# Second attention layer: Q and K projections computed from split float32r weights and activations, with two semaphores merged away to make room

A Trainium2 kernel in raw Bass, reviewed for correctness before it was run.

## The reference

~~~python
import numpy as np
import jax
import jax.numpy as jnp
def _softmax(x, axis=-1):
    return jax.nn.softmax(x, axis=axis)
def _gelu(x):
    return jax.nn.gelu(x, approximate=True)
def _silu(x):
    return jax.nn.silu(x)
def _sigmoid(x):
    return jax.nn.sigmoid(x)
def _layernorm(x, axis=-1, eps=1e-05):
    m = jnp.mean(x, axis=axis, keepdims=True)
    v = jnp.var(x, axis=axis, keepdims=True)
    return (x - m) / jnp.sqrt(v + eps)
def _scatter_add(tgt, idx, src, axis=0):
    return tgt.at[idx].add(src)
def _segment_sum(src, seg, n):
    return jax.ops.segment_sum(src, seg, n)
kernel_name = 'mk_hybrid_d1_jaxref_r8_3efc69'
def setup_inputs(seed: int=0):
    np.random.seed(seed)
    _w = jnp.asarray
    def _L0_attn_a_setup():
        import jax, jax.numpy as jnp
        import numpy as np
        BASE_FREQUENCY = 10000.0
        LRP = 17
        MIN_L = 1.0 - LRP / 100.0
        SDT_L = (BASE_FREQUENCY - MIN_L * BASE_FREQUENCY) * 2.0
        ARM_ATTENTION = 2.0
        HEADS_DIM = 64
        def _nrope(xs, base, angle_range):
            N, T, d = xs.shape
            half = d // 2
            inv_freq = base ** (-jnp.arange(half, dtype=jnp.float32) / half)
            pos = jnp.arange(T, dtype=jnp.float32)
            scale = angle_range / jnp.maximum(T - 1, 1)
            ang = pos[:, None] * inv_freq[None, :] * scale
            cos, sin = (jnp.cos(ang), jnp.sin(ang))
            x1, x2 = (xs[..., :half], xs[..., half:])
            return jnp.concatenate([x1 * cos - x2 * sin, x1 * sin + x2 * cos], axis=-1)
        key = jax.random.key(seed)
        ks = jax.random.split(key, 9)
        B, T, E = (4, 128, 128)
        x = jax.random.normal(ks[0], (B, T, E), dtype=jnp.float32)
        def w(k):
            return jax.random.normal(k, (E, E), dtype=jnp.float32) * 0.02
        z = jnp.zeros((E,), dtype=jnp.float32)
        return {'x': x, 'Wq': w(ks[1]), 'bq': z, 'Wk': w(ks[2]), 'bk': z, 'Wv': w(ks[3]), 'bv': z, 'Wo': w(ks[4]), 'bo': z, 'nrope_freq': jnp.zeros((1,), dtype=jnp.float32)}
    _L0_attn_a_in = _L0_attn_a_setup()
    def _L0_attn_b_setup():
        import jax, jax.numpy as jnp
        import numpy as np
        import math
        HIDDEN = 128
        HEADS = 16
        HEAD = HIDDEN // HEADS
        B, N = (2, 256)
        NEG_INF = -10000.0
        key = jax.random.key(seed)
        k1, k2, k3, k4, k5 = jax.random.split(key, 5)
        s = 1.0 / math.sqrt(HIDDEN)
        return {'encodings': jax.random.normal(k1, (B, N, HIDDEN), dtype=jnp.float32), 'attn_w': jax.random.uniform(k2, (3 * HIDDEN, HIDDEN), minval=-s, maxval=s, dtype=jnp.float32), 'attn_b': jax.random.uniform(k3, (3 * HIDDEN,), minval=-s, maxval=s, dtype=jnp.float32), 'out_w': jax.random.uniform(k4, (HIDDEN, HIDDEN), minval=-s, maxval=s, dtype=jnp.float32), 'out_b': jax.random.uniform(k5, (HIDDEN,), minval=-s, maxval=s, dtype=jnp.float32)}
    _L0_attn_b_in = _L0_attn_b_setup()
    def _L0_ffn_setup():
        import jax, jax.numpy as jnp
        import numpy as np
        D_IN, D_HID = (128, 512)
        def _ternary(key, shape):
            return jax.random.randint(key, shape, -1, 2).astype(jnp.float32)
        def _tlin(x, w, s):
            return jnp.einsum('bsi,oi->bso', x, w) * s
        key = jax.random.key(seed)
        ks = jax.random.split(key, 12)
        inv = lambda fan: 1.0 / np.sqrt(fan).astype(np.float32)
        return {'x': jax.random.normal(ks[0], (4, 256, D_IN), dtype=jnp.float32), 'w1_w': _ternary(ks[1], (D_HID, D_IN)), 'w1_s': jax.random.uniform(ks[2], (D_HID,), dtype=jnp.float32) * inv(D_IN), 'w2_w': _ternary(ks[3], (D_HID, D_IN)), 'w2_s': jax.random.uniform(ks[4], (D_HID,), dtype=jnp.float32) * inv(D_IN), 'h1_w': _ternary(ks[5], (D_HID, D_HID)), 'h1_s': jax.random.uniform(ks[6], (D_HID,), dtype=jnp.float32) * inv(D_HID), 'h2_w': _ternary(ks[7], (D_HID, D_HID)), 'h2_s': jax.random.uniform(ks[8], (D_HID,), dtype=jnp.float32) * inv(D_HID), 'w3_w': _ternary(ks[9], (D_IN, D_HID)), 'w3_s': jax.random.uniform(ks[10], (D_IN,), dtype=jnp.float32) * inv(D_HID)}
    _L0_ffn_in = _L0_ffn_setup()
    _d = {'L0_attn_a_x': _L0_attn_a_in['x'], 'L0_attn_a_Wq': _L0_attn_a_in['Wq'], 'L0_attn_a_bq': _L0_attn_a_in['bq'], 'L0_attn_a_Wk': _L0_attn_a_in['Wk'], 'L0_attn_a_bk': _L0_attn_a_in['bk'], 'L0_attn_a_Wv': _L0_attn_a_in['Wv'], 'L0_attn_a_bv': _L0_attn_a_in['bv'], 'L0_attn_a_Wo': _L0_attn_a_in['Wo'], 'L0_attn_a_bo': _L0_attn_a_in['bo'], 'L0_attn_a_nrope_freq': _L0_attn_a_in['nrope_freq'], 'L0_attn_b_attn_w': _L0_attn_b_in['attn_w'], 'L0_attn_b_attn_b': _L0_attn_b_in['attn_b'], 'L0_attn_b_out_w': _L0_attn_b_in['out_w'], 'L0_attn_b_out_b': _L0_attn_b_in['out_b'], 'L0_ffn_w1_w': _L0_ffn_in['w1_w'], 'L0_ffn_w1_s': _L0_ffn_in['w1_s'], 'L0_ffn_w2_w': _L0_ffn_in['w2_w'], 'L0_ffn_w2_s': _L0_ffn_in['w2_s'], 'L0_ffn_h1_w': _L0_ffn_in['h1_w'], 'L0_ffn_h1_s': _L0_ffn_in['h1_s'], 'L0_ffn_h2_w': _L0_ffn_in['h2_w'], 'L0_ffn_h2_s': _L0_ffn_in['h2_s'], 'L0_ffn_w3_w': _L0_ffn_in['w3_w'], 'L0_ffn_w3_s': _L0_ffn_in['w3_s']}
    _x0 = _d['L0_attn_a_x']
    _d['L0_attn_a_x'] = jax.random.normal(jax.random.fold_in(jax.random.key(seed), 1), (16, 256, 128), dtype=_x0.dtype)
    del _x0
    return _d
def reference(L0_attn_a_x, L0_attn_a_Wq, L0_attn_a_bq, L0_attn_a_Wk, L0_attn_a_bk, L0_attn_a_Wv, L0_attn_a_bv, L0_attn_a_Wo, L0_attn_a_bo, L0_attn_a_nrope_freq, L0_attn_b_attn_w, L0_attn_b_attn_b, L0_attn_b_out_w, L0_attn_b_out_b, L0_ffn_w1_w, L0_ffn_w1_s, L0_ffn_w2_w, L0_ffn_w2_s, L0_ffn_h1_w, L0_ffn_h1_s, L0_ffn_h2_w, L0_ffn_h2_s, L0_ffn_w3_w, L0_ffn_w3_s):
    def _L0_attn_a_ref(x, Wq, bq, Wk, bk, Wv, bv, Wo, bo, nrope_freq):
        import jax, jax.numpy as jnp
        import numpy as np
        BASE_FREQUENCY = 10000.0
        LRP = 17
        MIN_L = 1.0 - LRP / 100.0
        SDT_L = (BASE_FREQUENCY - MIN_L * BASE_FREQUENCY) * 2.0
        ARM_ATTENTION = 2.0
        HEADS_DIM = 64
        def _nrope(xs, base, angle_range):
            N, T, d = xs.shape
            half = d // 2
            inv_freq = base ** (-jnp.arange(half, dtype=jnp.float32) / half)
            pos = jnp.arange(T, dtype=jnp.float32)
            scale = angle_range / jnp.maximum(T - 1, 1)
            ang = pos[:, None] * inv_freq[None, :] * scale
            cos, sin = (jnp.cos(ang), jnp.sin(ang))
            x1, x2 = (xs[..., :half], xs[..., half:])
            return jnp.concatenate([x1 * cos - x2 * sin, x1 * sin + x2 * cos], axis=-1)
        B, T, E = x.shape
        HD = HEADS_DIM
        H = E // HD
        half = HD // 2
        q = (x @ Wq + bq).reshape(B, T, H, HD).transpose(0, 2, 1, 3)
        k = (x @ Wk + bk).reshape(B, T, H, HD).transpose(0, 2, 1, 3)
        v = (x @ Wv + bv).reshape(B, T, H, HD).transpose(0, 2, 1, 3)
        q_content, q_spatial = (q[..., :half], q[..., half:])
        k_content, k_spatial = (k[..., :half], k[..., half:])
        base = jax.nn.sigmoid(nrope_freq[0]) * SDT_L + MIN_L * BASE_FREQUENCY
        rng = ARM_ATTENTION * jnp.pi
        q_spatial = _nrope(q_spatial.reshape(B * H, T, half), base, rng).reshape(B, H, T, half)
        k_spatial = _nrope(k_spatial.reshape(B * H, T, half), base, rng).reshape(B, H, T, half)
        q = jnp.concatenate([q_content, q_spatial], axis=-1)
        k = jnp.concatenate([k_content, k_spatial], axis=-1)
        score = jnp.einsum('bhqd,bhkd->bhqk', q, k) / jnp.sqrt(jnp.float32(HD))
        attn = jax.nn.softmax(score, axis=-1)
        out = jnp.einsum('bhqk,bhkd->bhqd', attn, v)
        out = out.transpose(0, 2, 1, 3).reshape(B, T, E)
        return out @ Wo + bo
    def _L0_attn_b_ref(encodings, attn_w, attn_b, out_w, out_b):
        import jax, jax.numpy as jnp
        import numpy as np
        import math
        HIDDEN = 128
        HEADS = 16
        HEAD = HIDDEN // HEADS
        B, N = (2, 256)
        NEG_INF = -10000.0
        b, n, _ = encodings.shape
        qkv = encodings @ attn_w.T + attn_b
        qkv = qkv.reshape(b, n, HEADS, 3 * HEAD).transpose(0, 2, 1, 3)
        q, k, v = jnp.split(qkv, 3, axis=-1)
        mask = jnp.arange(n)[:, None] <= jnp.arange(n)[None, :]
        scores = jnp.einsum('bhki,bhqi->bhkq', k, q) / math.sqrt(HEAD)
        scores = jnp.where(mask, scores, NEG_INF)
        probs = jax.nn.softmax(scores, axis=2)
        combined = jnp.einsum('bhkq,bhkl->bhql', probs, v)
        out = combined.transpose(0, 2, 1, 3).reshape(b, n, HIDDEN)
        return out @ out_w.T + out_b
    def _L0_ffn_ref(x, w1_w, w1_s, w2_w, w2_s, h1_w, h1_s, h2_w, h2_s, w3_w, w3_s):
        import jax, jax.numpy as jnp
        import numpy as np
        D_IN, D_HID = (128, 512)
        def _ternary(key, shape):
            return jax.random.randint(key, shape, -1, 2).astype(jnp.float32)
        def _tlin(x, w, s):
            return jnp.einsum('bsi,oi->bso', x, w) * s
        h = jax.nn.silu(_tlin(x, w1_w, w1_s)) * _tlin(x, w2_w, w2_s)
        h = jax.nn.gelu(_tlin(h, h1_w, h1_s), approximate=False)
        h = jax.nn.gelu(_tlin(h, h2_w, h2_s), approximate=False)
        return _tlin(h, w3_w, w3_s)
    x = L0_attn_a_x
    x = x + _L0_attn_a_ref(_layernorm(x, axis=-1), L0_attn_a_Wq, L0_attn_a_bq, L0_attn_a_Wk, L0_attn_a_bk, L0_attn_a_Wv, L0_attn_a_bv, L0_attn_a_Wo, L0_attn_a_bo, L0_attn_a_nrope_freq)
    x = x + _L0_ffn_ref(_layernorm(x, axis=-1), L0_ffn_w1_w, L0_ffn_w1_s, L0_ffn_w2_w, L0_ffn_w2_s, L0_ffn_h1_w, L0_ffn_h1_s, L0_ffn_h2_w, L0_ffn_h2_s, L0_ffn_w3_w, L0_ffn_w3_s)
    x = x + _L0_attn_b_ref(_layernorm(x, axis=-1), L0_attn_b_attn_w, L0_attn_b_attn_b, L0_attn_b_out_w, L0_attn_b_out_b)
    x = x + _L0_ffn_ref(_layernorm(x, axis=-1), L0_ffn_w1_w, L0_ffn_w1_s, L0_ffn_w2_w, L0_ffn_w2_s, L0_ffn_h1_w, L0_ffn_h1_s, L0_ffn_h2_w, L0_ffn_h2_s, L0_ffn_w3_w, L0_ffn_w3_s)
    return x
_drawn_inputs = setup_inputs
def setup_inputs(seed=0):
    import zlib
    import numpy as np
    out = dict(_drawn_inputs(seed))
    spreads = {'L0_attn_a_bq': (0.0, 0.1),
     'L0_attn_a_bk': (0.0, 0.1),
     'L0_attn_a_bv': (0.0, 0.1),
     'L0_attn_a_bo': (0.0, 0.1)}
    factors = {}
    for name, (base, spread) in spreads.items():
        noise = np.random.default_rng([zlib.crc32(name.encode()), seed]).standard_normal(out[name].shape)
        drawn = base * np.exp(spread * noise) if base else spread * noise
        out[name] = jnp.asarray(drawn.astype(out[name].dtype))
    for name, factor in factors.items():
        out[name] = (out[name] * factor).astype(out[name].dtype)
    return out
~~~

## The kernel before

This version passed the check below.

Parts that the change does not touch are left out, as marked.

~~~python
from contextlib import ExitStack
import concourse.bass as bass
import numpy as np
from concourse import mybir
F32 = mybir.dt.float32
F32R = mybir.dt.float32r
BF16 = mybir.dt.bfloat16
I32 = mybir.dt.int32
ALU = mybir.AluOpType
ACT = mybir.ActivationFunctionType
AX = mybir.AxisListType
P = 128
B, T, E = 16, 256, 128
SEQS = 2
TOK = SEQS * T
TILES = TOK // P
BLOCKS = B * T // TOK
HID = 512
KC = HID // P
WCOLS = 2 * HID + 2 * KC * HID + KC * E
HA, DA = 2, 64
HALF_A = DA // 2
BASE_FREQUENCY, MIN_L = 10000.0, 0.83
SDT_L = (BASE_FREQUENCY - MIN_L * BASE_FREQUENCY) * 2.0
ANGLE_STEP = 2.0 * np.pi / (T - 1)
BELOW_PI = 3.1415925
SCALE_A = DA**-0.5
HB, DB = 16, 8
GROUPS = 4
QUART = P // GROUPS
SCALE_B = DB**-0.5
MASKED = -1e30
EPS = 1e-5
COLS = {}
# ... lines 35 to 37 left out
N_COLS = sum(n for _, n in COLS.values())
ROWS = ("bv", "bo", "bv_b", "bo_b")
# ... lines 40 to 52 left out
def build(nc, io):
    ctx = ExitStack()
    with ctx:
        scope = [ctx]
        def sb(name, shape, dt=F32):
            return scope[-1].enter_context(nc.sbuf_tensor(name, shape, dt))
        def sem(name):
            return ctx.enter_context(nc.semaphore(name))
        banks5 = ctx.enter_context(nc.psum_tensor("banks5", [P, 5, 512], F32))
        banks = [banks5[:, i, :] for i in range(5)]
        banks3 = ctx.enter_context(nc.psum_tensor("banks3", [P, 3, 512], F32))
        X = sb("X", [P, B * T // P, E])
# ... lines 65 to 105 left out
        CONSTANTS = 5
# ... lines 107 to 172 left out
        LAST = BLOCKS - 1
        FIRST_BLOCK, SECOND_BLOCK = Block(0, 0), Block(0, 1)
        LAST_BLOCK = Block(BLOCKS // 2 - 1, 1)
# ... lines 176 to 185 left out
        SLOTS = QUART // DB
        q_dram = [nc.dram_tensor(f"b_q_dram{i}", (HB, SLOTS, DB, TOK), F32) for i in range(2)]
        k_dram = [nc.dram_tensor(f"b_k_dram{i}", (HB, SLOTS, DB, TOK), F32) for i in range(2)]
        o_dram = nc.dram_tensor("b_o_dram", (GROUPS, P, TOK), F32)
        inv_dram = nc.dram_tensor("b_inv_dram", (HB, TOK), F32)
# ... lines 191 to 195 left out
        def pool_b_constants(pool):
# ... lines 197 to 199 left out
            pool.wait_ge(s_cr, 1)
            nc.gpsimd.memset(constant_rows[0:1, 1, :], 1.0).then_inc(s_cr, 1)
            pool.wait_ge(s_cp, 2)
            nc.gpsimd.affine_select(out=ident_b[:, :], in_=ident_b[:, :], compare_op=ALU.not_equal, fill=1.0,
# ... lines 204 to 206 left out
        def sp_b_constants(sp):
            sp.dma_start(wB[:, :, :], io["wB"].rearrange("p (w e) -> p w e", e=E)).then_inc(s_wB, 16)
            sp.wait_ge(s_cr, 2)
            for i in range(2):
# ... lines 211 to 213 left out
        def attention_a(link):
            wA = sb("wA", [P, 5, E])
            W_CONTENT, W_SPATIAL, W_SWAPPED, WV, WO = range(5)
            C = sb("cosines", [P, T])
            S = sb("sines", [P, T])
# ... lines 219 to 244 left out
            s_tr = sem("a_rope_tables_ready")
            s_xT = sem("a_xnT_ready")
            s_wc = sem("a_content_product")
            s_ws = sem("a_spatial_product")
            s_wr = sem("a_swapped_product")
            s_v = sem("a_v_product")
            s_st = sem("a_rope_straight")
            s_tu = sem("a_rope_turned")
            s_ro = sem("a_rope_added")
            s_bc = sem("a_content_bias_scaled")
            s_co = sem("a_content_ready")
            s_mc = sem("a_content_rows_moved")
            s_ms = sem("a_spatial_rows_moved")
            s_vr = sem("a_v_ready")
            s_sc = sem("a_scores")
            s_nm = sem("a_negative_max")
            s_ex = sem("a_exponentials")
            s_in_ = sem("a_inverse_total")
            s_pt = [sem(f"a_probabilities_transposed{h}") for h in range(HA)]
# ... lines 264 to 283 left out
            UNITS = SEQS * HA
            MOVES = 2
            HALF_P = P // 2
# ... lines 287 to 295 left out
            def pool_tables(pool):
                nc.gpsimd.iota(posi[:, :], pattern=[[1, T]], base=0, channel_multiplier=0).then_inc(s_tab, 1)
                pool.wait_ge(s_cols, 16)
                pool.wait_ge(s_tabd, 3)
                nc.gpsimd.tensor_tensor(tcol[:, 3:4], tcol[:, 2:3], col("exponent"), ALU.pow).then_inc(s_tab, 1)
            def act_tables(act):
                act.wait_ge(s_cols, 16)
                nc.scalar.activation(tcol[:, 0:1], col("freq"), ACT.Exp, scale=-1.0).then_inc(s_taba, 1)
                act.wait_ge(s_tabd, 6)
                nc.scalar.activation(tab[1][:, :], tab[0][:, :], ACT.Sin).then_inc(s_taba, 1)
                nc.scalar.activation(tab[2][:, :], tab[3][:, :], ACT.Sin).then_inc(s_taba, 1)
            def dve_tables(dve):
                dve.wait_ge(s_cols, 16)
                nc.vector.tensor_tensor(b_content[:, :], col("b_content"), col("factor"), ALU.mult).then_inc(s_bc, 1)
                dve.wait_ge(s_taba, 1)
                nc.vector.tensor_scalar_add(tcol[:, 1:2], tcol[:, 0:1], 1.0).then_inc(s_tabd, 1)
                dve.wait_ge(s_tabd, 1)
                nc.vector.reciprocal(tcol[:, 4:5], tcol[:, 1:2]).then_inc(s_tabd, 1)
                dve.wait_ge(s_tabd, 2)
                nc.vector.tensor_scalar(tcol[:, 2:3], tcol[:, 4:5], SDT_L, MIN_L * BASE_FREQUENCY,
                                        ALU.mult, ALU.add).then_inc(s_tabd, 1)
            def dve_angles(dve):
                dve.wait_ge(s_tab, 2)
                nc.vector.tensor_copy(tab[1][:, :], posi[:, :]).then_inc(s_tabd, 1)
                dve.wait_ge(s_tabd, 4)
                nc.vector.tensor_scalar(tab[2][:, :], tab[1][:, :], tcol[:, 3:4], float(ANGLE_STEP / 2),
                                        ALU.mult, ALU.mult).then_inc(s_tabd, 1)
                dve.wait_ge(s_tabd, 5)
                nc.vector.tensor_scalar_min(tab[0][:, :], tab[2][:, :], BELOW_PI)
                nc.vector.tensor_scalar(tab[3][:, :], tab[2][:, :], -1.0, float(np.pi / 2),
                                        ALU.mult, ALU.add).then_inc(s_tabd, 1)
            def dve_products(dve):
                dve.wait_ge(s_taba, 3)
                dve.wait_ge(s_cols, 16)
                nc.vector.tensor_tensor(tab[0][:, :], tab[1][:, :], tab[2][:, :], ALU.mult).then_inc(s_tabd, 1)
                nc.vector.tensor_tensor(tab[3][:, :], tab[1][:, :], tab[1][:, :], ALU.mult).then_inc(s_tabd, 1)
                dve.wait_ge(s_tabd, 8)
                nc.vector.tensor_scalar(S[:, :], tab[0][:, :], col("sign"), 2.0, ALU.mult, ALU.mult).then_inc(s_tr, 1)
                nc.vector.tensor_scalar(tab[1][:, :], tab[3][:, :], col("factor"), -2.0,
                                        ALU.mult, ALU.mult).then_inc(s_tabd, 1)
                dve.wait_ge(s_tabd, 9)
                nc.vector.tensor_scalar_add(C[:, :], tab[1][:, :], col("factor")).then_inc(s_tr, 1)
            def pe_T(pe, n):
                wait(pe, s_vr, n.t)
                norm.pe(pe, n, misc)
            def pe_swapped(pe, n):
                pe.wait_ge(s_xT, n.t + 1)
                project(misc, wA[:, W_SWAPPED, :], xnT[n.odd][:, :]).then_inc(s_wr, 1)
            def pe_content(pe, n):
                wait(pe, s_co, n.t)
# ... lines 346 to 349 left out
            def pe_v(pe, n):
                pe.wait_ge(s_tu, n.t + 1)
                token_major(misc, xnT[n.odd][:, :], wA[:, WV, :]).then_inc(s_v, 1)
            def pe_scores(pe, b, s):
                if s == 0:
# ... lines 355 to 462 left out
            def pe_tail(pe, at, c):
                if (at, c) == ("first", 0):
                    pe.wait_ge(link["next"]["split_written"], 2)
                    pe_out(pe, LAST_BLOCK, o_bank, spatial_bank)
            def act_xT(act, n):
                act.wait_ge(norm.read, n.t + 1)
                nc.scalar.activation(xnT[n.odd][:, :], misc[:, :], ACT.Copy).then_inc(s_xT, 1)
            def act_content(act, n):
                act.wait_ge(s_wc, n.t + 1)
                wait(act, s_mc, 16 * MOVES * n.t)
                nc.scalar.activation(content[:, :], content_bank[:, :], ACT.Identity, bias=b_content[:, :],
                                     scale=col("factor")).then_inc(s_co, 1)
            def act_exp(act, b, s):
                act.wait_ge(s_nm, SEQS * b.t + s + 1)
# ... lines 477 to 484 left out
            def act_probT(act, b, s, h):
                act.wait_ge(s_pt[h], SEQS * b.t + s + 1)
                wait(act, s_pv, SEQS * b.t + s)
                nc.scalar.activation(probT[h][:, :, :], pT_bank[h][:, :].rearrange("p (k q) -> p k q", k=2),
                                     ACT.Copy).then_inc(s_pc[h], 1)
            def act_out(act, b):
                act.wait_ge(s_pv, SEQS * (b.t + 1))
                wait(act, s_y, b.t)
                nc.scalar.activation(oT[:, :], o_bank[:, :], ACT.Copy).then_inc(s_oc, 1)
            def act_body(act, b, before, one, two):
                n1, n2 = b.after(1), b.after(2)
# ... lines 496 to 510 left out
                if one:
                    act_exp(act, n1, 0)
                if two:
                    act_content(act, n2)
                if is_block(b, 0):
                    ffn["beside"]["act"](act, n2)
            def act_program(act):
                act_xT(act, FIRST_BLOCK)
                nc.scalar.preload_act_table(ACT.Exp)
                act.wait_ge(s_bc, 1)
                act_content(act, FIRST_BLOCK)
                act_xT(act, SECOND_BLOCK)
                ffn["beside"]["act"](act, FIRST_BLOCK)
                act_exp(act, FIRST_BLOCK, 0)
                act_content(act, SECOND_BLOCK)
                ffn["beside"]["act"](act, SECOND_BLOCK)
                act_body(act, FIRST_BLOCK, False, True, True)
                run_inner(act, act_body)
                nxt = link["next"]
# ... lines 530 to 543 left out
            def dve_swapped(dve, n):
                dve.wait_ge(s_wr, n.t + 1)
                wait(dve, s_ro, n.t)
                nc.vector.scalar_tensor_tensor(
                    out=as_seqs(turned[:, :]), in0=as_seqs(misc[:, :]), scalar=col("b_swapped"),
                    in1=S[:, :].unsqueeze(1).to_broadcast([P, SEQS, T]), op0=ALU.add, op1=ALU.mult).then_inc(s_tu, 1)
            def dve_spatial(dve, n):
                dve.wait_ge(s_ws, n.t + 1)
                wait(dve, s_ro, n.t)
                nc.vector.scalar_tensor_tensor(
                    out=as_seqs(straight[:, :]), in0=as_seqs(spatial_bank[:, :]), scalar=col("b_spatial"),
                    in1=C[:, :].unsqueeze(1).to_broadcast([P, SEQS, T]), op0=ALU.add, op1=ALU.mult).then_inc(s_st, 1)
            def dve_v(dve, n):
                dve.wait_ge(s_v, n.t + 1)
                nc.vector.tensor_tensor(v[n.odd][:, :, :], tiles_of(misc), row4("bv"), ALU.add).then_inc(s_vr, 1)
            def dve_max(dve, b, s):
                dve.wait_ge(s_sc, SEQS * b.t + s + 1)
                wait(dve, s_ex, UNITS * (b.t - 1) + HA * (s + 1))
                nc.vector.reduce_max(nm[s][:, :, :], score[:, :, :].rearrange("p h (q k) -> p h q k", q=2),
                                     AX.X, negate=True).then_inc(s_nm, 1)
            def dve_inverse(dve, b):
                dve.wait_ge(s_ex, UNITS * (b.t + 1))
# ... lines 566 to 654 left out
            def pool_body(pool, b, before, one, two):
                if two:
                    norm.pool(pool, b.after(2), True)
                    norm.pool_shift(pool, b.after(2))
                nc.gpsimd.tensor_tensor(xblk(b.t), xblk(b.t), row4("bo"), ALU.add).then_inc(s_bo, 1)
                if not two:
                    link["next"]["norm"].pool(pool, FIRST_BLOCK)
# ... lines 662 to 670 left out
            def pool_program(pool):
# ... lines 672 to 681 left out
                pool.wait_ge(s_nm, SEQS * BLOCKS)
                nc.gpsimd.tensor_tensor(xblk(LAST), xblk(LAST), row4("bo"), ALU.add).then_inc(s_bo, 1)
                nxt["norm"].pool(pool, b1)
                for c in range(KC):
# ... lines 686 to 690 left out
        GENERAL = ((0, 0), (0, 1), (1, 0))
        WHOLE = ((0, 0), (0, 1))
        def ffn_weights():
# ... lines 694 to 699 left out
            s_lo = sem("f_weights_lo")
            sc = sb("f_scales", [P, 2, KC])
            s_sc = sem("f_scales_ready")
            n = WCOLS // piece
            some = sb("f_lo_in_piece", [P, WCOLS // piece])
            some_row = sb("f_lo_in_row", [P, 1])
            ones = sb("f_ones", [P, 1])
            flag = sb("f_lo_anywhere", [1, 1], I32)
            s_sm = sem("f_lo_counted")
            s_cnt = sem("f_lo_summed")
            s_all = sem("f_lo_total")
            s_flag = sem("f_lo_flag_ready")
            def sp_piece(sp, b, fresh):
                if not fresh:
                    sp.wait_ge(s_lo, b.t - 1)
                sp.dma_start(stage[:, b.odd, :], io["wF"][:, bass.ds(piece * b.t, piece)]).then_inc(s_w[b.odd], 16)
            def act_piece(act, b):
                act.wait_ge(s_w[b.odd], 16 * (b.pair + 1))
                nc.scalar.activation(whi[:, bass.ds(piece * b.t, piece)], stage[:, b.odd, :], ACT.Copy).then_inc(s_hi, 1)
            def pool_piece(pool, b):
                at = bass.ds(piece * b.t, piece)
                pool.wait_ge(s_hi, b.t + 1)
                nc.gpsimd.tensor_tensor(wlo[:, at], stage[:, b.odd, :], whi[:, at].bitcast(F32),
                                        ALU.subtract).then_inc(s_lo, 1)
            def dve_piece(dve, b):
                dve.wait_ge(s_lo, b.t + 1)
                wait(dve, s_sm, b.t)
                unread = h_split[0][0][:, 0:2, :].rearrange("p k t -> p (k t)")[:, 0:piece]
                nc.vector.tensor_scalar(unread, wlo[:, bass.ds(piece * b.t, piece)].bitcast(F32), 0.0, None,
                                        ALU.not_equal, ALU.add, accum_out=some[:, bass.ds(b.t, 1)]).then_inc(s_sm, 1)
            def dve_scales(dve):
                dve.wait_ge(s_cols, 16)
                s1, s2 = COLS["s1"][0], COLS["s2"][0]
                nc.vector.tensor_scalar_mul(sc[:, 0, :], cols[:, s1:s1 + KC], 0.5).then_inc(s_sc, 1)
                dve.wait_ge(s_sc, 1)
                nc.vector.tensor_tensor(sc[:, 1, :], sc[:, 0, :], cols[:, s2:s2 + KC], ALU.mult).then_inc(s_sc, 1)
                nc.vector.memset(ones[:, :], 1.0).then_inc(s_sc, 1)
            def dve_total(dve):
                dve.wait_ge(s_sm, n)
                nc.vector.reduce_sum(some_row[:, :], some[:, :], AX.X).then_inc(s_cnt, 1)
            def dve_flag(dve):
                dve.wait_ge(s_all, 1)
                nc.vector.tensor_copy(flag[:, :], banks[1][0:1, 0:1]).then_inc(s_flag, 1)
            def pe_total(pe):
                pe.wait_ge(s_cnt, 1)
                pe.wait_ge(s_sc, 3)
                mm(banks[1][0:1, 0:1], some_row[:, :], ones[:, :]).then_inc(s_all, 1)
            ffn["beside"] = {"act": act_piece, "dve": dve_piece, "pool": pool_piece}
            ffn.update(flag=flag, s_flag=s_flag, whi=whi, wlo=wlo, s_lo=s_lo, n=n, sc=sc, s_sc=s_sc)
            at = 0
            for name, k, m in (("w1", 1, HID), ("w2", 1, HID), ("h1", KC, HID), ("h2", KC, HID), ("w3", KC, E)):
                ffn[name] = [w[:, at:at + k * m].rearrange("p (k m) -> p k m", k=k) for w in (whi, wlo)]
                at += k * m
            ffn.update(dve_total=dve_total, dve_flag=dve_flag, pe_total=pe_total, dve_scales=dve_scales, sp_piece=sp_piece)
        def feed_forward(layer, link):
            F = layer
# ... lines 756 to 761 left out
            GATES_BEHIND = ((0,), (1,), (), (2, 3))
# ... lines 763 to 966 left out
            def dve_glo(dve, b, c):
                dve.wait_ge(s_gf, 2 * KC * b.t + KC + c + 1)
                dve.wait_ge(s_ghi[c % 2], 4 * b.t + 2 + c // 2 + 1)
                nc.vector.tensor_tensor(g2lo[:, c, :], gf[c % 2][:, :], g2hi[:, c, :].bitcast(F32),
                                        ALU.subtract).then_inc(s_glo[c % 2], 1)
            def pool_hlo(pool, n, c):
                pool.wait_ge(s_hhi, KC * n.t + c + 1)
                pool.wait_ge(s_hf[c % 2], 2 * n.t + c // 2 + 1)
                nc.gpsimd.tensor_tensor(hlo[n.odd][:, c, :], hf[c % 2][:, :], hhi[n.odd][:, c, :].bitcast(F32),
                                        ALU.subtract).then_inc(s_hlo[c % 2], 1)
            def pool_glo(pool, b, second, c):
                hi, lo = (g2hi, g2lo) if second else (g1hi, g1lo)
                pool.wait_ge(s_gf, 2 * KC * b.t + KC * second + c + 1)
                pool.wait_ge(s_ghi[c % 2], 4 * b.t + 2 * second + c // 2 + 1)
                nc.gpsimd.tensor_tensor(lo[:, c, :], gf[c % 2][:, :], hi[:, c, :].bitcast(F32),
                                        ALU.subtract).then_inc(s_glo[c % 2], 1)
            def pool_body(pool, b, before, one, two):
                prev, nxt = link["prev"], link["next"]
# ... lines 985 to 1008 left out
                         act_tanh=act_tanh, act=act_program, act_tail=act_tail, dve_xlo=dve_xlo, dve_gate=dve_gate, dve_hlo=dve_hlo,
                         dve=dve_program, dve_tail=dve_tail, dve_down=dve_down, pool_hlo=pool_hlo, pool=pool_program)
        def attention_b(link):
            WQ, WK, WV, WO = range(4)
            REP = 2 * DB
            PAIRS, HALVES = 2, 2
            qs, ks = h_split
            va, prob = b_values, b_prob
            split = {k: sb(f"b_{k}", [P, TOK], F32R) for k in ("q_hi", "q_lo", "k_hi", "k_lo")}
            seg = sb("b_segment_max", [P, GROUPS, SEQS, GROUPS, 3])
            mx = [sb(f"b_max{i}", [P, SEQS, 2, GROUPS, PAIRS]) for i in range(HALVES)]
            nmT = [sb(f"b_negative_max{i}", [2 * GROUPS, TOK], F32R) for i in range(HALVES)]
            o_sb = sb("b_o", [P, GROUPS, TOK])
            oT = sb("b_oT", [P, TOK])
            DEN_COLS = HB * TOK // P
            den = sb("b_den", [P, DEN_COLS])
            den_inv = sb("b_den_inv", [P, DEN_COLS])
            inv = sb("b_inv", [P, TOK])
            oTn = sb("b_oTn", [P, TOK])
            misc = banks[0]
            first_pass = banks5[:, 1:5, :]
            second_pass = banks3[:, 0:2, :]
            second_spare = banks5[:, 1:3, :]
            o_bank = banks3[:, 2, :]
            norm = Norm("b")
            s_c = sem("b_buffers_filled")
            s_xT = sem("b_xnT_ready")
            s_q, s_k, s_v = sem("b_q_product"), sem("b_k_product"), sem("b_v_product")
            s_hi, s_lo, s_vr = sem("b_hi_ready"), sem("b_lo_ready"), sem("b_v_ready")
            s_st = [sem(f"b_rows_stored{i}") for i in range(2)]
            s_ld = [[sem(f"b_rows_loaded{half}_{i}") for i in range(2)] for half in range(HALVES)]
            s_p1 = sem("b_first_scores")
            s_red = sem("b_segments_reduced")
            s_mx = sem("b_max_ready")
            s_mt = sem("b_max_transposed")
            s_nm = sem("b_negative_max_ready")
            s_ml = [[sem(f"b_max_rows_loaded{half}_{i}") for i in range(2)] for half in range(HALVES)]
# ... lines 1046 to 1061 left out
            STEPS = SEQS * GROUPS
            UNITS = STEPS * PAIRS
            HALF = STEPS // HALVES
            MAX1_AT, T_AT, Q_AT, K_AT, V_AT, MAX0_AT, OUT_AT = 0, 1, 2, 3, 4, 6, 7
            INVERSE_AT, NORMALISE_AT, STATS_AT = 3, 6, 6
            GATE_AT = {2: 0, 4: 1, 6: 2}
            HEAD_PAIR = 1
            LOADS = 16 * 2
            STORES = 16 * 6
# ... lines 1071 to 1073 left out
                return slice(QUART * j, QUART * (j + 1))
            def pe_T(pe, n):
                norm.pe(pe, n, misc)
            def pe_q(pe, n):
                pe.wait_ge(s_xT, n.t + 1)
                project(misc, wB[:, WQ, :], xnT[n.odd][:, :]).then_inc(s_q, 1)
            def pe_k(pe, n):
                pe.wait_ge(s_lo, 2 * n.t + 1)
                project(misc, wB[:, WK, :], xnT[n.odd][:, :]).then_inc(s_k, 1)
            def pe_v(pe, n, tiles=range(TILES)):
                for s in tiles:
                    last = mm(misc[:, s * P:(s + 1) * P], xnT[n.odd][:, s * P:(s + 1) * P], wB[:, WV, :])
                if s == TILES - 1:
                    last.then_inc(s_v, 1)
            def pe_out(pe, b, bank=misc):
                pe.wait_ge(s_on, b.t + 2)
                token_major(bank, oTn, wB[:, WO, :]).then_inc(s_y, 1)
            def pe_first(pe, m, n, pairs):
                g, s = group(n)
# ... lines 1093 to 1204 left out
            def pe_between(pe, b, n, before, two):
                n1, n2 = b.after(1), b.after(2)
                if n == MAX1_AT:
                    pe.wait_ge(s_nm, HALVES * b.t + 1)
                    pe_maxT(pe, b, 1)
                if two and n == T_AT:
                    pe.wait_ge(s_nm, HALVES * (b.t + 1))
                    pe_T(pe, n2)
                if two and n == Q_AT:
                    pe_q(pe, n2)
                if two and n == K_AT:
                    pe_k(pe, n2)
                if n == V_AT:
                    if two:
                        pe.wait_ge(s_lo, 2 * (b.t + 3))
                    else:
                        pe.wait_ge(s_nm, HALVES * (b.t + 1))
                    pe_v(pe, n1, range(TILES // 2))
                if n == V_AT + 1:
                    pe_v(pe, n1, range(TILES // 2, TILES))
                if n == MAX0_AT:
# ... lines 1226 to 1235 left out
            def pe_front(pe, b, at, c):
                if is_block(b, LAST - 1):
                    if at == "first" and c == 1:
                        pe.wait_ge(s_wB, 16)
                        pe.wait_ge(link["prev"]["split_written"], BLOCKS)
                        pe_T(pe, FIRST_BLOCK)
# ... lines 1242 to 1245 left out
                    if at == "second" and c == 0:
                        pe.wait_ge(s_lo, 2)
                        pe_v(pe, FIRST_BLOCK)
                    if at == "second" and c == 2:
# ... lines 1250 to 1255 left out
                if is_block(b, LAST):
# ... lines 1257 to 1261 left out
                    if at == "second" and c == 1:
                        pe.wait_ge(s_lo, 4)
                        pe_maxT(pe, FIRST_BLOCK, 0)
            def pe_begin(pe, parts):
# ... lines 1266 to 1275 left out
                pe.wait_ge(s_done, LAST)
                nxt["pe_T"](pe, SECOND_BLOCK)
            def pe_tail(pe, at, c):
                if (at, c) == ("second", KC - 1):
                    pe.wait_ge(s_oc, GROUPS * BLOCKS)
                    pe_out(pe, LAST_BLOCK, o_bank)
            def act_xT(act, n):
                act.wait_ge(norm.read, n.t + 1)
                nc.scalar.activation(xnT[n.odd][:, :], misc[:, :], ACT.Copy).then_inc(s_xT, 1)
            def act_hi(act, n, k):
                act.wait_ge(s_k if k else s_q, n.t + 1)
                wait(act, s_st[1 - n.odd], STORES * (n.pair + n.odd))
                nc.scalar.activation(split["k_hi" if k else "q_hi"][:, :], misc[:, :], ACT.Identity,
                                     bias=col("bk_b" if k else "bq_b")).then_inc(s_hi, 1)
            def act_exp(act, b, n, p):
                act.wait_ge(s_p2, UNITS * b.t + PAIRS * n + p + 1)
                if is_block(b, LAST) and n > 1:
                    act.wait_ge(s_pv if p else s_pv0, n - 1 + (STEPS * b.t if p else 0))
                elif p == 0:
# ... lines 1295 to 1298 left out
            def act_out(act, b, g):
                act.wait_ge(s_pv, STEPS * b.t + SEQS * (g + 1))
                if g == 0:
                    wait(act, s_os, 16 * b.t)
                nc.scalar.activation(o_sb[:, g, :], o_bank[:, :], ACT.Copy).then_inc(s_oc, 1)
            def act_max(act, m, half):
                act.wait_ge(s_mt, HALVES * m.t + half + 1)
                wait(act, s_ml[half][1 - m.odd], 16 * (m.pair + m.odd))
                nc.scalar.activation(nmT[half][:, :], misc[0:2 * GROUPS, :], ACT.Copy, scale=-1.0).then_inc(s_nm, 1)
            def act_max_rows(act, m, half):
                act.wait_ge(s_nm, HALVES * m.t + half + 1)
# ... lines 1310 to 1312 left out
            def act_body(act, b, before, one, two):
                prev, nxt = link["prev"], link["next"]
                n1, n2 = b.after(1), b.after(2)
                for n in range(STEPS):
                    act_exp(act, b, n, 0)
                    if not one and n == MAX1_AT + 1:
                        act_max_rows(act, b, 1)
                    if one and n == MAX1_AT:
                        act_max(act, b, 1)
                    if two and n == T_AT:
                        act_xT(act, n2)
                    if two and n == Q_AT:
                        act_hi(act, n2, 0)
                    if two and n == K_AT:
                        act_hi(act, n2, 1)
                    if one and n == MAX0_AT:
                        act_max(act, n1, 0)
                    act_exp(act, b, n, 1)
                    if one and n == MAX1_AT:
                        act_max_rows(act, b, 1)
                    if one and n == MAX0_AT:
                        act_max_rows(act, n1, 0)
                    if is_block(b, 0) and n == 0:
                        prev["act_tail"](act)
                    if n and n % SEQS == 0:
                        act_out(act, b, n // SEQS - 1)
                    if before and n == 0:
                        act_out(act, b.after(-1), GROUPS - 1)
                    if not one and n == MAX1_AT:
                        act_max(act, b, 1)
                    if not one and n == T_AT:
                        act.wait_ge(s_pv, STEPS * LAST)
                        nxt["act_xhi"](act, FIRST_BLOCK)
                    if not one and n in GATE_AT:
                        nxt["act_tanh"](act, FIRST_BLOCK, GATE_AT[n], HEAD_PAIR)
                if not one:
                    act_out(act, b, GROUPS - 1)
                    nxt["act_tanh"](act, FIRST_BLOCK, KC - 1, HEAD_PAIR)
                    nxt["act_xhi"](act, SECOND_BLOCK)
            def act_front(act, b, at, c):
                if is_block(b, LAST - 1):
                    n, c0 = (FIRST_BLOCK, 1) if at == "first" else (SECOND_BLOCK, 2)
                    if c == c0:
                        act_xT(act, n)
                    if c in (c0 + 1, c0 + 2):
                        act_hi(act, n, c - c0 - 1)
                if is_block(b, LAST) and (at, c) == ("first", 0):
                    act_hi(act, SECOND_BLOCK, 1)
                if is_block(b, LAST) and (at, c) == ("second", 2):
                    act_max(act, FIRST_BLOCK, 0)
# ... lines 1363 to 1365 left out
                act_body(act, FIRST_BLOCK, False, True, True)
                run_inner(act, act_body)
                act_body(act, LAST_BLOCK, True, False, False)
            def dve_lo(dve, n, k):
                dve.wait_ge(s_hi, 2 * n.t + k + 1)
                hi, lo = (split[("k_" if k else "q_") + part] for part in ("hi", "lo"))
                nc.vector.scalar_tensor_tensor(out=lo[:, :], in0=misc[:, :], scalar=col("bk_b" if k else "bq_b"),
                                               in1=hi[:, :].bitcast(F32), op0=ALU.add,
                                               op1=ALU.subtract).then_inc(s_lo, 1)
            def dve_v(dve, n):
                dve.wait_ge(s_v, n.t + 1)
                nc.vector.tensor_tensor(
                    va[n.odd][:, :, :, 0:DB], misc[:, :].rearrange("p (s h d) -> p s h d", s=TILES, h=HB),
                    row4("bv_b").rearrange("p s (h d) -> p s h d", h=HB), ALU.add).then_inc(s_vr, 1)
            def dve_first(dve, m, n, pairs):
                g, s = group(n)
                for p in pairs:
                    dve.wait_ge(s_p1, UNITS * m.t + PAIRS * n + PAIRS - p)
                    nc.vector.reduce_max(seg[:, g, s, 2 * p:2 * p + 2, :],
                                         first_pass[:, 2 * p:2 * p + 2, 0:3 * P].rearrange("p b (c k) -> p b c k", c=3),
                                         AX.X).then_inc(s_red, 1)
            def dve_max(dve, m, half):
                dve.wait_ge(s_red, UNITS * m.t + UNITS // HALVES * (half + 1))
# ... lines 1389 to 1394 left out
            def dve_inverse(dve, b):
                dve.wait_ge(s_ol, 32 * (b.t + 1))
                nc.vector.reciprocal(den_inv[:, :], den[:, :]).then_inc(s_inv, 1)
            def dve_down(dve, b, bank=misc):
                dve.wait_ge(s_y, b.t + 1)
                dve.wait_ge(s_bo, b.t + 1)
                nc.vector.tensor_tensor(xblk(b.t), tiles_of(bank), xblk(b.t), ALU.add).then_inc(s_done, 1)
            def dve_body(dve, b, before, one, two):
# ... lines 1403 to 1406 left out
                for n in range(STEPS):
                    if is_block(b, 0) and n == 0:
                        norm.dve_stats(dve, n2)
                    elif two and n == 0:
                        norm.dve_apply(dve, n2, False)
                    if three and n == STATS_AT:
                        norm.dve_stats(dve, b.after(3))
                    if one:
                        dve_first(dve, n1, n, (1,))
                    if two and n == Q_AT:
                        dve_lo(dve, n2, 0)
                    if two and n == K_AT:
                        dve_lo(dve, n2, 1)
                    if one and n == V_AT + 1:
                        dve_v(dve, n1)
                    if one and before and n == OUT_AT:
                        dve_down(dve, b.after(-1))
                    if one:
                        dve_first(dve, n1, n, (0,))
# ... lines 1426 to 1491 left out
            def pool_normalise(pool, b):
                pool.wait_ge(s_ol, 32 * (b.t + 1))
                pool.wait_ge(s_il, 16 * (b.t + 1))
                nc.gpsimd.tensor_tensor(oTn[:, :], oT[:, :], inv[:, :], ALU.mult).then_inc(s_on, 1)
            def pool_bias(pool, b):
                pool.wait_ge(link["prev"]["done"], b.t + 1)
                pool.wait_ge(norm.xn, TILES * (b.t + 1))
                nc.gpsimd.tensor_tensor(xblk(b.t), xblk(b.t), row4("bo_b"), ALU.add).then_inc(s_bo, 1)
            def pool_body(pool, b, before, one, two):
                nxt = link["next"]
# ... lines 1502 to 1511 left out
                        nxt["norm"].pool(pool, FIRST_BLOCK)
                    if not one and n == 3:
                        nxt["norm"].pool(pool, SECOND_BLOCK)
                    if one and before and n == 4:
                        pool_bias(pool, b.after(-1))
                if not one:
                    pool_normalise(pool, b.after(-1))
                    pool_bias(pool, b.after(-1))
            def pool_front(pool, b, at, c):
                if is_block(b, LAST - 2) and (at, c) == ("second", 1):
                    norm.pool(pool, FIRST_BLOCK)
                if is_block(b, LAST - 1) and (at, c) == ("first", KC - 1):
                    norm.pool(pool, SECOND_BLOCK)
            def pool_program(pool):
                pool.sem_inc(s_on, 1)
                pool_body(pool, FIRST_BLOCK, False, True, True)
                run_inner(pool, pool_body)
                pool_body(pool, LAST_BLOCK, True, False, False)
            def pool_tail(pool, c):
# ... lines 1531 to 1540 left out
            def sp_store_rows(sp, n, v, name):
                dram, parts = (q_dram, ("hi", "lo", "hi")) if name == "q" else (k_dram, ("hi", "hi", "lo"))
                sp.wait_ge(s_lo, v[f"{name}_lo"])
                for c, part in enumerate(parts):
                    sp.dma_start(dram[n.odd].ap()[:, c, :, :], split[f"{name}_{part}"][:, :].bitcast(F32))\
# ... lines 1546 to 1562 left out
            def sp_out_store(sp, b, v):
# ... lines 1564 to 1567 left out
                sp.wait_ge(s_os, v["stored"])
                sp.wait_ge(s_on, v["read"])
                view = o_dram.ap().rearrange("g (j r) t -> (g j) r t", r=QUART)
                sp.dma_start(den[:, :], view[:, DB, :].rearrange("h (c t) -> h c t", t=DEN_COLS)).then_inc(s_ol, 16)
                sp.dma_start(oT[:, :], view[:, 0:DB, :]).then_inc(s_ol, 16)
            def sp_inverse_store(sp, b, v):
                sp.wait_ge(s_inv, v["read"])
                sp.dma_start(inv_dram.ap().rearrange("h (c t) -> h c t", t=DEN_COLS), den_inv[:, :]).then_inc(s_is, 16)
            def sp_inverse_load(sp, b, v):
# ... lines 1577 to 1698 left out
def host_layout(d):
    f = np.float32
    a = {k: np.asarray(v) for k, v in d.items()}
    A = lambda n: a["L0_attn_a_" + n]
# ... lines 1703 to 1730 left out
def kernel(**inputs):
# ... lines 1732 to 1735 left out
    io = {k[3:]: nc.dram_tensor(k, v.shape, F32, kind="ExternalInput").ap() for k, v in arrays.items()}
    io["out"] = nc.dram_tensor("y", (B * T, E), F32, kind="ExternalOutput").ap()
# ... lines 1738 to 1741 left out
~~~

## The change

For blocks 2 to 7 of the second attention, the change replaces the full-fp32 Q and K projections with three float32r matmuls over rounded and residual parts: `w_hi*x_hi`, `w_lo*x_hi` and `w_hi*x_lo`. ScalarE makes the high parts. VectorE subtracts to get the activation residual and GpSimd to get the weight residual, both while the preceding feed-forward or attention step keeps TensorE busy. The copy into `xnT`, still needed for V, moves behind the second exponential of the step. Two older semaphores, `s_bc` and `s_cnt`, are folded into existing counters to pay for `s_xh` and `s_xl`.

~~~diff
--- before.py
+++ after.py
@@ -250,9 +250,8 @@
             s_v = sem("a_v_product")
             s_st = sem("a_rope_straight")
             s_tu = sem("a_rope_turned")
             s_ro = sem("a_rope_added")
-            s_bc = sem("a_content_bias_scaled")
             s_co = sem("a_content_ready")
             s_mc = sem("a_content_rows_moved")
             s_ms = sem("a_spatial_rows_moved")
             s_vr = sem("a_v_ready")
@@ -305,9 +304,9 @@
                 nc.scalar.activation(tab[1][:, :], tab[0][:, :], ACT.Sin).then_inc(s_taba, 1)
                 nc.scalar.activation(tab[2][:, :], tab[3][:, :], ACT.Sin).then_inc(s_taba, 1)
             def dve_tables(dve):
                 dve.wait_ge(s_cols, 16)
-                nc.vector.tensor_tensor(b_content[:, :], col("b_content"), col("factor"), ALU.mult).then_inc(s_bc, 1)
+                nc.vector.tensor_tensor(b_content[:, :], col("b_content"), col("factor"), ALU.mult)
                 dve.wait_ge(s_taba, 1)
                 nc.vector.tensor_scalar_add(tcol[:, 1:2], tcol[:, 0:1], 1.0).then_inc(s_tabd, 1)
                 dve.wait_ge(s_tabd, 1)
                 nc.vector.reciprocal(tcol[:, 4:5], tcol[:, 1:2]).then_inc(s_tabd, 1)
@@ -516,9 +515,9 @@
                     ffn["beside"]["act"](act, n2)
             def act_program(act):
                 act_xT(act, FIRST_BLOCK)
                 nc.scalar.preload_act_table(ACT.Exp)
-                act.wait_ge(s_bc, 1)
+                act.wait_ge(s_tr, 1)
                 act_content(act, FIRST_BLOCK)
                 act_xT(act, SECOND_BLOCK)
                 ffn["beside"]["act"](act, FIRST_BLOCK)
                 act_exp(act, FIRST_BLOCK, 0)
@@ -705,9 +704,8 @@
             some_row = sb("f_lo_in_row", [P, 1])
             ones = sb("f_ones", [P, 1])
             flag = sb("f_lo_anywhere", [1, 1], I32)
             s_sm = sem("f_lo_counted")
-            s_cnt = sem("f_lo_summed")
             s_all = sem("f_lo_total")
             s_flag = sem("f_lo_flag_ready")
             def sp_piece(sp, b, fresh):
                 if not fresh:
@@ -735,14 +733,14 @@
                 nc.vector.tensor_tensor(sc[:, 1, :], sc[:, 0, :], cols[:, s2:s2 + KC], ALU.mult).then_inc(s_sc, 1)
                 nc.vector.memset(ones[:, :], 1.0).then_inc(s_sc, 1)
             def dve_total(dve):
                 dve.wait_ge(s_sm, n)
-                nc.vector.reduce_sum(some_row[:, :], some[:, :], AX.X).then_inc(s_cnt, 1)
+                nc.vector.reduce_sum(some_row[:, :], some[:, :], AX.X).then_inc(s_sm, 1)
             def dve_flag(dve):
                 dve.wait_ge(s_all, 1)
                 nc.vector.tensor_copy(flag[:, :], banks[1][0:1, 0:1]).then_inc(s_flag, 1)
             def pe_total(pe):
-                pe.wait_ge(s_cnt, 1)
+                pe.wait_ge(s_sm, n + 1)
                 pe.wait_ge(s_sc, 3)
                 mm(banks[1][0:1, 0:1], some_row[:, :], ones[:, :]).then_inc(s_all, 1)
             ffn["beside"] = {"act": act_piece, "dve": dve_piece, "pool": pool_piece}
             ffn.update(flag=flag, s_flag=s_flag, whi=whi, wlo=wlo, s_lo=s_lo, n=n, sc=sc, s_sc=s_sc)
@@ -1014,8 +1012,12 @@
             PAIRS, HALVES = 2, 2
             qs, ks = h_split
             va, prob = b_values, b_prob
             split = {k: sb(f"b_{k}", [P, TOK], F32R) for k in ("q_hi", "q_lo", "k_hi", "k_lo")}
+            w_hi = sb("b_weights_hi", [P, 2, E], F32R)
+            w_lo = sb("b_weights_lo", [P, 2, E], F32R)
+            x_hi = sb("b_xn_hi", [P, TOK], F32R)
+            x_lo = sb("b_xn_lo", [P, TOK], F32R)
             seg = sb("b_segment_max", [P, GROUPS, SEQS, GROUPS, 3])
             mx = [sb(f"b_max{i}", [P, SEQS, 2, GROUPS, PAIRS]) for i in range(HALVES)]
             nmT = [sb(f"b_negative_max{i}", [2 * GROUPS, TOK], F32R) for i in range(HALVES)]
             o_sb = sb("b_o", [P, GROUPS, TOK])
@@ -1032,8 +1034,9 @@
             o_bank = banks3[:, 2, :]
             norm = Norm("b")
             s_c = sem("b_buffers_filled")
             s_xT = sem("b_xnT_ready")
+            s_xh, s_xl = sem("b_weights_and_xn_hi"), sem("b_weights_and_xn_lo")
             s_q, s_k, s_v = sem("b_q_product"), sem("b_k_product"), sem("b_v_product")
             s_hi, s_lo, s_vr = sem("b_hi_ready"), sem("b_lo_ready"), sem("b_v_ready")
             s_st = [sem(f"b_rows_stored{i}") for i in range(2)]
             s_ld = [[sem(f"b_rows_loaded{half}_{i}") for i in range(2)] for half in range(HALVES)]
@@ -1079,8 +1082,19 @@
                 project(misc, wB[:, WQ, :], xnT[n.odd][:, :]).then_inc(s_q, 1)
             def pe_k(pe, n):
                 pe.wait_ge(s_lo, 2 * n.t + 1)
                 project(misc, wB[:, WK, :], xnT[n.odd][:, :]).then_inc(s_k, 1)
+            def pe_in_parts(pe, w):
+                for i, (left, right) in enumerate(((w_hi, x_hi), (w_lo, x_hi), (w_hi, x_lo))):
+                    last = mm(misc[:, :], left[:, w, :], right[:, :], start=i == 0, stop=i == 2)
+                return last
+            def pe_q_in_parts(pe, n):
+                pe.wait_ge(s_xT, n.t + 1)
+                pe.wait_ge(s_xl, n.t)
+                pe_in_parts(pe, WQ).then_inc(s_q, 1)
+            def pe_k_in_parts(pe, n):
+                pe.wait_ge(s_lo, 2 * n.t + 1)
+                pe_in_parts(pe, WK).then_inc(s_k, 1)
             def pe_v(pe, n, tiles=range(TILES)):
                 for s in tiles:
                     last = mm(misc[:, s * P:(s + 1) * P], xnT[n.odd][:, s * P:(s + 1) * P], wB[:, WV, :])
                 if s == TILES - 1:
@@ -1210,11 +1224,11 @@
                 if two and n == T_AT:
                     pe.wait_ge(s_nm, HALVES * (b.t + 1))
                     pe_T(pe, n2)
                 if two and n == Q_AT:
-                    pe_q(pe, n2)
+                    pe_q_in_parts(pe, n2)
                 if two and n == K_AT:
-                    pe_k(pe, n2)
+                    pe_k_in_parts(pe, n2)
                 if n == V_AT:
                     if two:
                         pe.wait_ge(s_lo, 2 * (b.t + 3))
                     else:
@@ -1281,8 +1295,12 @@
                     pe_out(pe, LAST_BLOCK, o_bank)
             def act_xT(act, n):
                 act.wait_ge(norm.read, n.t + 1)
                 nc.scalar.activation(xnT[n.odd][:, :], misc[:, :], ACT.Copy).then_inc(s_xT, 1)
+            def act_x_hi(act, n):
+                act.wait_ge(norm.read, n.t + 1)
+                act.wait_ge(s_k, n.t)
+                nc.scalar.activation(x_hi[:, :], misc[:, :], ACT.Copy).then_inc(s_xh, 1)
             def act_hi(act, n, k):
                 act.wait_ge(s_k if k else s_q, n.t + 1)
                 wait(act, s_st[1 - n.odd], STORES * (n.pair + n.odd))
                 nc.scalar.activation(split["k_hi" if k else "q_hi"][:, :], misc[:, :], ACT.Identity,
@@ -1319,9 +1337,9 @@
                         act_max_rows(act, b, 1)
                     if one and n == MAX1_AT:
                         act_max(act, b, 1)
                     if two and n == T_AT:
-                        act_xT(act, n2)
+                        act_x_hi(act, n2)
                     if two and n == Q_AT:
                         act_hi(act, n2, 0)
                     if two and n == K_AT:
                         act_hi(act, n2, 1)
@@ -1329,8 +1347,10 @@
                         act_max(act, n1, 0)
                     act_exp(act, b, n, 1)
                     if one and n == MAX1_AT:
                         act_max_rows(act, b, 1)
+                    if two and n == T_AT:
+                        act_xT(act, n2)
                     if one and n == MAX0_AT:
                         act_max_rows(act, n1, 0)
                     if is_block(b, 0) and n == 0:
                         prev["act_tail"](act)
@@ -1349,8 +1369,11 @@
                     act_out(act, b, GROUPS - 1)
                     nxt["act_tanh"](act, FIRST_BLOCK, KC - 1, HEAD_PAIR)
                     nxt["act_xhi"](act, SECOND_BLOCK)
             def act_front(act, b, at, c):
+                if is_block(b, LAST - 2) and (at, c) == ("second", KC - 1):
+                    act.wait_ge(s_wB, 16)
+                    nc.scalar.activation(w_hi[:, :, :], wB[:, 0:2, :], ACT.Copy).then_inc(s_xh, 1)
                 if is_block(b, LAST - 1):
                     n, c0 = (FIRST_BLOCK, 1) if at == "first" else (SECOND_BLOCK, 2)
                     if c == c0:
                         act_xT(act, n)
@@ -1371,8 +1394,12 @@
                 hi, lo = (split[("k_" if k else "q_") + part] for part in ("hi", "lo"))
                 nc.vector.scalar_tensor_tensor(out=lo[:, :], in0=misc[:, :], scalar=col("bk_b" if k else "bq_b"),
                                                in1=hi[:, :].bitcast(F32), op0=ALU.add,
                                                op1=ALU.subtract).then_inc(s_lo, 1)
+            def dve_x_lo(dve, n):
+                dve.wait_ge(s_xh, n.t)
+                nc.vector.tensor_tensor(x_lo[:, :], misc[:, :], x_hi[:, :].bitcast(F32),
+                                        ALU.subtract).then_inc(s_xl, 1)
             def dve_v(dve, n):
                 dve.wait_ge(s_v, n.t + 1)
                 nc.vector.tensor_tensor(
                     va[n.odd][:, :, :, 0:DB], misc[:, :].rearrange("p (s h d) -> p s h d", s=TILES, h=HB),
@@ -1412,8 +1439,10 @@
                     if three and n == STATS_AT:
                         norm.dve_stats(dve, b.after(3))
                     if one:
                         dve_first(dve, n1, n, (1,))
+                    if two and n == T_AT:
+                        dve_x_lo(dve, n2)
                     if two and n == Q_AT:
                         dve_lo(dve, n2, 0)
                     if two and n == K_AT:
                         dve_lo(dve, n2, 1)
@@ -1517,8 +1546,12 @@
                 if not one:
                     pool_normalise(pool, b.after(-1))
                     pool_bias(pool, b.after(-1))
             def pool_front(pool, b, at, c):
+                if is_block(b, LAST - 1) and (at, c) == ("second", KC - 1):
+                    pool.wait_ge(s_xh, 1)
+                    nc.gpsimd.tensor_tensor(w_lo[:, :, :], wB[:, 0:2, :], w_hi[:, :, :].bitcast(F32),
+                                            ALU.subtract).then_inc(s_xl, 1)
                 if is_block(b, LAST - 2) and (at, c) == ("second", 1):
                     norm.pool(pool, FIRST_BLOCK)
                 if is_block(b, LAST - 1) and (at, c) == ("first", KC - 1):
                     norm.pool(pool, SECOND_BLOCK)
~~~

## The check

The check is the build for the chip, then a run in the instruction-level simulator with its race detector on. The run must end, and the outputs must be finite and agree with the reference within bounds. The ways it can end:

A. it passes
B. a data race: two accesses to the same memory (SBUF, PSUM or DRAM) that nothing orders, a PSUM bank conflict among them
C. a semaphore race: a wait that different increments can meet, or an increment or clear that is not ordered with a wait and can change what the wait sees
D. deadlock or hang: instructions wait on each other for ever, whether the build finds the cycle, the simulator stops, or the run times out
E. NaN or inf turns up in an output or on the way
F. wrong values: finite, but they differ from the reference by more than the check allows
G. a read of memory that was never written or still holds another tile's data, or an access out of bounds
H. the build refuses the kernel: no space, an operand or instruction that the hardware rules do not allow, or a check of the builder such as low-precision accumulation
I. the chip stops the program with an error

## The review, before the run

**Counts of the new semaphores.** `s_xh` gets 1 from `w_hi`, then one from each `act_x_hi` for blocks 2 to 7, so after block t it stands at t. `dve_x_lo` waits `s_xh, n.t` and the pool waits for 1; both match. `s_xl` gets 1 from `w_lo` on GpSimd and one per `dve_x_lo`. `pe.wait_ge(s_xl, n.t)` therefore needs 2 for block 2, which takes both increments whatever their order. Safe.

**`x_hi`, `x_lo`, single buffers.** `act.wait_ge(s_k, n.t)` holds the rewrite until the previous block's K product has read them. `dve_x_lo` inherits that through `s_xh`. TensorE reads them after `s_xl`. Safe.

**`w_hi`, `w_lo`.** ACT waits `s_wB`, the pool waits `s_xh`, and PE gets both through `s_xl`. This needs the feed-forward to call `act_front` at `LAST - 2`, `("second", KC - 1)`. `pool_front` already uses `LAST - 2`, and `act_front` already needs `c = 3` at "second". Likely fine.

**`s_bc` to `s_tr`.** `b_content` is written earlier in VectorE's stream than `S`. The passing kernel already relies on a later increment covering an earlier instruction: `tab[0]` from `tensor_scalar_min` carries none. `dve_products` needs `s_taba` 3 from the table code. `act_program` does not contain that code, and its Exp preload suggests the Sin tables come before it. No cycle is visible.

**`s_cnt` to `s_sm`.** There are n piece increments, then the sum, and PE waits for `n + 1`. Exact.

**Deadlock in the body.** VectorE now blocks at step 1, between its two `dve_first` calls, on ACT and PE work of step 1. `dve_lo` already blocks the same way at step 2. ACT delays `act_xT` past `act_exp(b, 1, 1)`, while PE needs `s_xT` only at step 2. The second-pass scores of step 1 should be issued before that.

**`misc`, the least trusted place.** After `pe_T(n2)`, bank 0 has three readers:
- `act_x_hi` on ScalarE;
- `dve_x_lo` on VectorE, ordered after it by `s_xh`;
- `act_xT` on ScalarE, which waits only for `norm.read, n.t + 1`, already satisfied by then.

Between `act_x_hi` and `act_xT` stands `act_exp(b, 1, 1)`, which waits on a second-pass product from PE. PE's first-pass work around that point should need reductions from step 0, or at most pair 1 of step 1. VectorE issues all of those before `dve_x_lo`, so none of them orders it.

Nothing makes `act_xT` wait for `s_xl`, and nothing makes `dve_x_lo` wait for `s_xT`. PE waits for both, which protects the later write but does not separate the two readers. ScalarE and VectorE may therefore read the same 512 columns of one bank, on all 128 partitions, at once.

The Trainium skill's "PSUM — Partial Sum Buffer" page counts this as a bank collision even when both sides only read. In the code shown from the passing version, `act_hi` and `dve_lo` share this bank but are chained by `s_hi`; no unordered pair of readers is visible. The exponential, roughly 1 µs, gives VectorE a head start, but a late VectorE still overlaps. An ordering-based detector would report it whatever the timing. The remaining doubt is whether the detector counts a read against a read.

**Space.** The new buffers add 1 + 1 + 2 + 2 = 6 KiB per partition. Reuse of `h_split` suggests SBUF is tight, and the total is not visible. The semaphore count is unchanged, two out and two in.

**Numerics and shapes.** The dropped `w_lo*x_lo` term is second order. `w_hi[:, w, :]` with WQ=0 and WK=1 matches `wB[:, 0:2, :]`. The accumulation starts at i=0 and stops at i=2 in one bank. float32r outputs on ACT, DVE and Pool have precedents here.

Chances: A 36%, B 46%, C 2%, D 5%, E 1%, F 2%, G 1%, H 6%, I 1%.

Forecast: B

## The result

The version failed with a data race.

~~~text
PsumBankConflict: PSUM bank conflict (core 0): DVE READ(banks5) and the earlier Activation READ(banks5) both use PSUM bank 0, partitions 0-31, and nothing orders them: the earlier instruction is Activation instruction #348 and engine DVE is only synchronized with Activation instructions through #346. Two engines may not access one 2048-byte PSUM bank within the same 32-partition quadrant at the same time, reads included and whether or not their bytes overlap (here partitions 0-127 on Activation and 0-127 on DVE): the bank is one single-ported RAM per partition and the hardware does not arbitrate. On trn2 the NEFF runs to completion and NRT reports TRAINIUM_NC_ERROR_TYPE_PSUM_COLLISION (NRT_EXEC_COMPLETED_WITH_ERR, code 1004), a colliding read can return corrupted data and a colliding Activation or DVE write is mostly dropped; measured for every pairing of a PE write, an Activation read or write and a DVE read or write in one block, clean across quadrants and across banks. Order the two with a semaphore wait, or put them on different banks. (neuron-cc's scheduler fences such pairs, in a pass concourse does not run; Tile serializes the accesses to each PSUM bank.)
Prior Instruction I-1205 : ACT Activation wait:S[b_xn_transposed]>=3 out=[dt.float32@xnT0_set:[[512, 128], [1, 512]]] in=[dt.float32@banks5_set:[[2560, 128], [1, 512]], 0, 1, 0] func=ActivationFunctionType.Copy  update:S[b_xnT_ready]++1
Current Instruction I-3130 : DVE TensorTensor wait:S[b_weights_and_xn_hi]>=2 out=[dt.float32r@b_xn_lo_set:[[512, 128], [1, 512]]] in=[dt.float32@banks5_set:[[2560, 128], [1, 512]], dt.float32@b_xn_hi_set:[[512, 128], [1, 512]]] op=AluOpType.subtract  update:S[b_weights_and_xn_lo]++1
~~~

## The repair

A later version passed the same check. Against the failing version:

~~~diff
--- before.py
+++ after.py
@@ -1343,18 +1343,19 @@
                         act_hi(act, n2, 0)
                     if two and n == K_AT:
                         act_hi(act, n2, 1)
                     if one and n == MAX0_AT:
                         act_max(act, n1, 0)
                     act_exp(act, b, n, 1)
                     if one and n == MAX1_AT:
                         act_max_rows(act, b, 1)
                     if two and n == T_AT:
+                        act.wait_ge(s_xl, n2.t)
                         act_xT(act, n2)
                     if one and n == MAX0_AT:
                         act_max_rows(act, n1, 0)
                     if is_block(b, 0) and n == 0:
                         prev["act_tail"](act)
                     if n and n % SEQS == 0:
                         act_out(act, b, n // SEQS - 1)
                     if before and n == 0:
                         act_out(act, b.after(-1), GROUPS - 1)
~~~

## Why

After `pe_T(n2)` the bank `misc` holds the transposed activations of block n2 and has three readers. `act_x_hi` reads it on ScalarE. `dve_x_lo` reads it on VectorE, after `dve.wait_ge(s_xh, n.t)`. `act_xT` reads it on ScalarE again, from its new place behind `act_exp(act, b, n, 1)`.

`misc` is `banks[0]`, which is bank 0 of `banks5`. The first reader is ordered before the second by `s_xh`. Nothing orders the second and the third. `act_xT` waits only for `act.wait_ge(norm.read, n.t + 1)`, which `act_x_hi` had already met, and `dve_x_lo` does not wait for `s_xT`.

The tool's message fits this pair. The ScalarE instruction waits for `b_xn_transposed` at 3 and writes `xnT0_set`. With `n.t + 1` = 3 that is block 2, and it is `act_xT`. The VectorE instruction waits for `b_weights_and_xn_hi` at 2, reads bank 0 and `b_xn_hi_set`, and writes `b_xn_lo_set`. With `n.t` = 2 it is `dve_x_lo` for the same block, so this is the body of block 0 at step `T_AT`.

VectorE is synchronized with ScalarE only through #346, and the conflicting read is #348. In code order `act_x_hi`, `act_exp(b, 1, 1)` and `act_xT` follow each other. So #346 is most likely `act_x_hi` with the exponential between, if the left-out part of `act_exp` issues no further ScalarE instruction. The wait on `s_xh` brings VectorE exactly that far and no further.

Before the change, no VectorE instruction in the lines shown read `misc` between `pe_T` and the Q product. The change added a VectorE reader and, in the same step, moved a ScalarE reader behind the increment of `s_xh`. Both matter. PE's waits for `s_xT` and `s_xl` in `pe_q_in_parts` keep the Q product from overwriting the bank early, but they join the two readers only afterwards.

The repair is the single line `act.wait_ge(s_xl, n2.t)` in front of `act_xT`. The count is exact. `s_xl` gets one increment from `w_lo` on GpSimd and one from each `dve_x_lo`, starting with block 2. Before `dve_x_lo` of block t it can reach at most t − 1. For block 2 the wait for 2 therefore needs `w_lo` and this block's `dve_x_lo`, and for each later block it needs that block's `dve_x_lo`.

The three readers now follow one another, on every trip where `two` holds. This is a cure, since the missing order exists afterwards whatever the timing. The wait closes no cycle: the repaired version passed, and `dve_x_lo` depends on `act_x_hi`, which stands earlier on ScalarE.

The replaced semaphores (`s_bc` by `s_tr`, `s_cnt` by `s_sm`), the weight parts and the three-term product are unchanged in the repaired version and have no part in the fault. Putting `act_xT` in front of `act_x_hi`, so that `s_xh` covers both reads, should also order the pair; not run.

The evidence does not settle what kept VectorE behind, nor whether or by how much the two reads overlapped in time.

## On a chip

Yes, if the two reads overlap: the Trainium skill's page "PSUM — Partial Sum Buffer" reports ScalarE-read with VectorE-read on one bank and quadrant as measured to raise `PSUM_COLLISION` with status 1004, and colliding readers mostly get wrong data. Here that could corrupt `xnT`, `x_lo` or both. No chip run is shown, so how often the reads would overlap is open.

## The review in hindsight

The review forecast B and named the fault. The deciding step was to list every reader of `misc` after `pe_T(n2)` and ask what orders each pair: "Nothing makes `act_xT` wait for `s_xl`, and nothing makes `dve_x_lo` wait for `s_xT`." It also saw that PE waiting for both does not separate the readers, and the tool reported exactly that pair.

One step was weaker: "The exponential, roughly 1 µs, gives VectorE a head start". The message calls the ScalarE read the earlier one. VectorE first has to pass `dve_first(dve, n1, n, (1,))`, which for block 1, step 1 waits for `s_p1` at 16 + 2 + 2 − 1 = 19. Nothing in the lines shown puts that ahead of `act_exp`, so no head start could be claimed. The conclusion did not rest on it.

The review left the verdict partly open on whether the detector counts a read against a read. The PSUM page it used states the rule for the chip, not for the detector; the message settles it with "reads included".

## What to carry to other kernels

When a change adds a second engine that reads a PSUM bank, or moves a read of that bank past a semaphore increment, list all readers of the bank and name the wait that orders each pair on different engines. Two unordered reads from different engines count as a conflict when they share a bank and a 32-partition quadrant. A third engine that waits for both readers protects its own later write and does not order the readers. Of the other engine's own instructions, a semaphore wait covers at most those issued up to the increment, so an instruction moved behind that increment loses that wait's cover.
